# A change to a kernel

A Trainium2 kernel in Tile for eight cores. Each change is traced through the code before it is run; then its result is given, and at the end why.

## The inputs

From the reference program:

~~~python
kernel_name = 'mk_conv_preact_d1_conv_nchw512_d28a3c'
_drawn_inputs = setup_float32
def setup_float32(seed: int = 0):
    np.random.seed(seed)
    _w = jnp.asarray
    def _rec_inputs():
        import jax
        import jax.numpy as jnp
        _gk = jax.random.key(0)
        x = -0.0002928 + 1 * jax.random.normal(jax.random.fold_in(_gk, 1), (4, 512, 64, 32), jnp.float32)
        return x
    x = _rec_inputs()
    def _L0_conv_setup():
        import jax, jax.numpy as jnp
        import numpy as np
        HEADS = 8
        EPS = 1e-05
        def _layernorm(x, gamma, beta):
            mu = jnp.mean(x, axis=-1, keepdims=True)
            var = jnp.var(x, axis=-1, keepdims=True)
            return (x - mu) * jax.lax.rsqrt(var + EPS) * gamma + beta
        key = jax.random.key(0)
        ks = jax.random.split(key, 4)
        dim = 512
        x = jax.random.normal(ks[0], (4, dim, 64, 32), dtype=jnp.float32)
        w_qkv = jax.random.normal(ks[1], (dim, 3 * dim), dtype=jnp.float32) * dim ** (-0.5)
        b_qkv = jnp.zeros((3 * dim,), jnp.float32)
        w_out = jax.random.normal(ks[2], (dim, dim), dtype=jnp.float32) * dim ** (-0.5)
        b_out = jnp.zeros((dim,), jnp.float32)
        gamma1 = jnp.ones((dim,), jnp.float32)
        beta1 = jnp.zeros((dim,), jnp.float32)
        gamma2 = jnp.ones((dim,), jnp.float32)
        beta2 = jnp.zeros((dim,), jnp.float32)
        return {'x': x, 'w_qkv': w_qkv, 'b_qkv': b_qkv, 'w_out': w_out, 'b_out': b_out, 'gamma1': gamma1, 'beta1': beta1, 'gamma2': gamma2, 'beta2': beta2}
    _L0_conv_all = _L0_conv_setup()
    _L0_conv_in = {k: v for k, v in _L0_conv_all.items() if k in ('w_qkv', 'b_qkv', 'w_out', 'b_out', 'gamma1', 'beta1', 'gamma2', 'beta2', )}
    del _L0_conv_all
    return {
        "x": x,
        "L0_conv_w_qkv": _L0_conv_in["w_qkv"],
        "L0_conv_b_qkv": _L0_conv_in["b_qkv"],
        "L0_conv_w_out": _L0_conv_in["w_out"],
        "L0_conv_b_out": _L0_conv_in["b_out"],
        "L0_conv_gamma1": _L0_conv_in["gamma1"],
        "L0_conv_beta1": _L0_conv_in["beta1"],
        "L0_conv_gamma2": _L0_conv_in["gamma2"],
        "L0_conv_beta2": _L0_conv_in["beta2"],
    }
def setup_float32(seed=0):
    import zlib
    import numpy as np
    out = dict(_drawn_inputs(seed))
    spreads = {'L0_conv_b_qkv': (0.0, 0.1),
     'L0_conv_b_out': (0.0, 0.1),
     'L0_conv_gamma1': (1.0, 0.2),
     'L0_conv_beta1': (0.0, 0.1),
     'L0_conv_gamma2': (1.0, 0.2),
     'L0_conv_beta2': (0.0, 0.1)}
    factors = {}
    for name, (base, spread) in spreads.items():
        noise = np.random.default_rng([zlib.crc32(name.encode()), seed]).standard_normal(out[name].shape)
        drawn = base * np.exp(spread * noise) if base else spread * noise
        out[name] = jnp.asarray(drawn.astype(out[name].dtype))
    for name, factor in factors.items():
        out[name] = (out[name] * factor).astype(out[name].dtype)
    return out
def setup_inputs():
    return {k: jnp.asarray(v).astype(jnp.bfloat16) for k, v in setup_float32(0).items()}
~~~

## The kernel

This version passes the check below.

~~~python
import ml_dtypes
import numpy as np
from concourse import bass, mybir
from concourse.replica_groups import get_cc_xor_peer_info
F32 = mybir.dt.float32
BF16 = mybir.dt.bfloat16
ACT = mybir.ActivationFunctionType
OP = mybir.AluOpType
ENG = mybir.EngineType
C = 512
CT = 4
TOK = 1024
DH = 64
NP = 4
KT = 8
NL = 4
LW = TOK // NL
CHUNKS = [(0, 256), (256, 256), (512, 256), (768, 128), (896, 128)]
NC_ = len(CHUNKS)
LAST = NC_ - 1
OUT = [(256, 1280), (512, 1536), (0, 1792), (768, 1152), (896, 1024)]
GROUPS = [list(range(8))]
SCALE = DH ** -0.5
SAFE_LO = 2.0 ** -60
SAFE_HI = 2.0 ** 60
def input_shard_spec():
    return {"x": (("core_a", "core_b"), None, "hbm", None)}
def kernel(tc, ins, outs):
    nc = tc.nc
    out = outs[0]
    x_d = ins["x"][0].rearrange("c f t -> c (f t)")
    out_d = out.rearrange("b (t p) f w -> b p t (f w)", p=128)
    with (
        tc.tile_pool(name="const", bufs=1) as cp,
        tc.tile_pool(name="work", bufs=2) as wp,
        tc.tile_pool(name="pt", bufs=13) as ptp,
        tc.tile_pool(name="sc", bufs=3, space=bass.MemoryType.PSUM) as scp,
        tc.tile_pool(name="acc", bufs=1, space=bass.MemoryType.PSUM) as accp,
        tc.tile_pool(name="tmp", bufs=1, space=bass.MemoryType.PSUM) as tmpp,
    ):
        x_sb = cp.tile([128, CT, TOK], BF16, name="x_sb")
        xh = cp.tile([128, CT, TOK], BF16, name="xh")
        res = x_sb
        wraw = cp.tile([128, CT, 3 * C], BF16, name="wraw")
        wg = cp.tile([128, CT, 3 * C], BF16, name="wg")
        woraw = cp.tile([128, CT, C], BF16, name="woraw")
        spare = wraw[:].rearrange("p t f -> p (t f)")
        wo = spare[:, 0:CT * C].rearrange("p (t f) -> p t f", t=CT)
        vecs = cp.tile([28, 128], BF16, name="vecs")
        vt = cp.tile([128, 28], F32, name="vt")
        vtb = cp.tile([128, 28], BF16, name="vtb")
        bvb = cp.tile([128, C], BF16, name="bvb")
        vbias = cp.tile([128, C], BF16, name="vbias")
        qb = cp.tile([128, NP], F32, name="qb")
        cvec = cp.tile([128, CT], F32, name="cvec")
        ident = cp.tile([128, 128], BF16, name="ident")
        ones = cp.tile([128, 512], BF16, name="ones")
        onec = cp.tile([128, 128], BF16, name="onec")
        gmat = cp.tile([128, 128], F32, name="gmat")
        eps = cp.tile([128, 1], F32, name="eps")
        stat = cp.tile([128, CT, 2], F32, name="stat")
        stat_r = cp.tile([128, CT, 2], F32, name="stat_r")
        NZ = sum(2 * NP * w // 128 for _, w in CHUNKS)
        rzs = cp.tile([128, NZ], F32, name="rzs")
        unsafe = cp.tile([1, 1], F32, name="unsafe")
        unsafe_r = cp.tile([1, 8, 1], F32, name="unsafe_r")
        unsafe_n = cp.tile([1, 1], mybir.dt.int32, name="unsafe_n")
        ks = [[cp.tile([128, TOK], BF16, name=f"k{s}_{p}") for p in range(NP)] for s in "or"]
        vs = [[cp.tile([128, KT, 2, DH + 1], BF16, name=f"v{s}_{p}") for p in range(NP)] for s in "or"]
        qs = [cp.tile([128, TOK], BF16, name=f"q_{p}") for p in range(NP)]
        o_sb = [spare[:, 2048 + 4 * q0:2048 + 4 * (q0 + w)].rearrange("p (i f) -> p i f", f=C) for q0, w in CHUNKS]
        allf = [cp.tile([128, 7, CT, w], BF16, name=f"allf{i}") for i, (_, w) in enumerate(CHUNKS[:LAST])]
        allf.append(cp.tile([128, 4, CT, 2, CHUNKS[LAST][1]], BF16, name="allfl"))
        fin = [cp.tile([128, CT, w], BF16, name=f"fin{i}")[:] for i, (_, w) in enumerate(CHUNKS[:LAST])]
        fin.append(allf[LAST][:, 0, :, 0, :])
        shared = [stat_r[:], unsafe_r[:]] + [t[:] for t in ks[1]] + [t[:] for t in vs[1]] + [t[:] for t in allf]
        nc.scalar.preload_act_table_set("natural_log_exp_and_others")
        with tc.collective(replica_groups=GROUPS, sems=3 + 2 * NP + 2 * LAST + 2, shared_outs=shared) as cc:
            s_stat, s_k0b, s_u, *rest = cc.sems
            s_k, s_v = rest[:NP], rest[NP:2 * NP]
            s_out = rest[2 * NP:]
            def to_sibling(dst, src, sem):
                n = 0
                for arm in tc.SwitchCoreId([ENG.Pool], n=128):
                    peer = get_cc_xor_peer_info(arm.logical, 1)
                    n = peer.peer_dma_mask.bit_count()
                    cc.remote_dma(dst, src, remote_sem=sem, pid=peer.peer_pid,
                                  routing_id=peer.peer_routing_id, dma_engine_mask=peer.peer_dma_mask)
                cc.wait_inc(sem, n, acquire=[dst])
            def far(r):
                return r >= 4
            def arrivals(base, rs):
                return sum(get_cc_xor_peer_info(base + i, i).peer_dma_mask.bit_count() for i in rs)
            def send(arm, dst, src, sem):
                peer = get_cc_xor_peer_info(arm.logical, arm.logical % 8)
                cc.remote_dma(dst, src, remote_sem=sem, pid=peer.peer_pid, routing_id=peer.peer_routing_id,
                              dma_engine_mask=peer.peer_dma_mask)
            def to_rank0(ci, h):
                w = CHUNKS[ci][1]
                ts = slice(2 * h, 2 * h + 2)
                sem = s_out[2 * ci + h]
                for arm in tc.SwitchCoreId([ENG.Pool, ENG.SP], n=128):
                    r = arm.logical % 8
                    if r:
                        send(arm, allf[ci][:, r - 1, ts], fin[ci][:, ts], sem)
                        continue
                    def put_out(i):
                        o = OUT[ci][i % 2]
                        nc.sync.dma_start(out=out_d[i // 2, :, ts, o:o + w], in_=allf[ci][:, i - 1, ts] if i else fin[ci][:, ts])
                    put_out(0)
                    cc.wait_inc(sem, arrivals(arm.logical, range(1, 8)), acquire=[allf[ci][:, :, ts]])
                    for i in range(1, 8):
                        put_out(i)
            def to_rank0_last():
                o, w, dst = OUT[LAST][0], CHUNKS[LAST][1], allf[LAST]
                near_s, far_s = s_out[-2:]
                for arm in tc.SwitchCoreId([ENG.Pool, ENG.SP], n=128):
                    r = arm.logical % 8
                    if r:
                        for t in range(CT):
                            send(arm, dst[:, r // 2, t, r % 2, :], fin[LAST][:, t], far_s if far(r) else near_s)
                        continue
                    for sem, rs in ((near_s, range(1, 4)), (far_s, range(4, 8))):
                        b0, b1 = rs[0] // 2, rs[-1] // 2 + 1
                        cc.wait_inc(sem, CT * arrivals(arm.logical, rs), acquire=[dst[:, b0:b1]])
                        for i in range(b0, b1):
                            nc.sync.dma_start(out=out_d[i, :, :, o:o + 2 * w], in_=dst[:, i].rearrange("p t h q -> p t (h q)"))
            half = nc.sync.partition_id() % 2
            for t in (3, 0, 1, 2):
                nc.scalar.dma_start(out=x_sb[:, t, 0:512], in_=x_d[128 * t:128 * (t + 1), 256:768])
            x_t = x_d.rearrange("(t p) q -> p t q", p=128)
            nc.sync.dma_start(out=x_sb[:, :, 512:768], in_=x_t[:, :, bass.ds(half * 768, 256)])
            nc.sync.dma_start(out=x_sb[:, :, 768:896], in_=x_t[:, :, bass.ds((1 - half) * 640 + 128, 128)])
            nc.sync.dma_start(out=x_sb[:, :, 896:1024], in_=x_t[:, :, bass.ds((1 - half) * 896, 128)])
            wq_d = ins["L0_conv_w_qkv"].rearrange("(t p) f -> p t f", p=128)
            def load_w(j, a, b):
                nc.sync.dma_start(out=wraw[:, :, C * j + a:C * j + b], in_=wq_d[:, :, C * j + a:C * j + b])
            def load_vec(i, name, n0=0):
                nc.gpsimd.dma_start(out=vecs[4 * i:4 * i + 4, :], in_=ins["L0_conv_" + name][n0:n0 + C].rearrange("(t p) -> t p", p=128))
            load_w(1, 0, 128)
            load_w(0, 0, 128)
            grp = np.arange(128) // 16
            nc.gpsimd.dma_start(out=ident[:], in_=nc.inline_tensor(np.eye(128).astype(ml_dtypes.bfloat16), name="ident_c")[:])
            load_vec(0, "gamma1")
            load_vec(1, "beta1")
            load_vec(5, "b_qkv")
            load_vec(2, "gamma2")
            load_vec(3, "beta2")
            load_vec(4, "b_out")
            nc.gpsimd.dma_start(out=gmat[:], in_=nc.inline_tensor(((grp[:, None] == grp[None, :]) / 32.0).astype(np.float32), name="gmat_c")[:])
            nc.vector.memset(ones[:], 1.0)
            nc.vector.memset(onec[:], 1.0 / C)
            nc.vector.memset(eps[:], 1e-5)
            for p in range(NP):
                nc.vector.memset(vs[0][p][:, :, :, DH:DH + 1], 1.0)
            gam1, bet1, gam2, bet2, bo, bq = (vt[:, 4 * i:4 * i + 4] for i in range(6))
            bet1b, bet2b = vtb[:, 4:8], vtb[:, 12:16]
            def tmp_ps(shape=(128, 512), dt=F32):
                return tmpp.tile(list(shape), dt, name="tmp")
            def scale_w(j, p0, p1, eng, ts=range(CT)):
                for t in ts:
                    cs = slice(C * j + 128 * p0, C * j + 128 * p1)
                    if eng is nc.scalar:
                        nc.scalar.activation(wg[:, t, cs], wraw[:, t, cs], ACT.Copy, scale=gam1[:, t:t + 1])
                    else:
                        eng.tensor_scalar(wg[:, t, cs], wraw[:, t, cs], gam1[:, t:t + 1], None, OP.mult)
            def warm(n, mv=None):
                ps = accp.tile([128, 512], F32, name="acc")
                for _ in range(n):
                    nc.tensor.matmul(ps[:], ones[:, 0:128], ones[:] if mv is None else mv, start=True, stop=True)
            with tc.manual_schedule(engines={ENG.PE, ENG.Activation, ENG.DVE, ENG.Pool}):
                bs = wp.tile([128, 3, 4, 6], F32, name="bs", bufs=1)
                junk = xh[:, 0, 0:512]
                part = wp.tile([128, 3, 2], F32, name="part", bufs=1)
                for t in (0, 1, 2):
                    for j in (0, 1):
                        nc.vector.bn_stats(bs[:, t, j, :], x_sb[:, t, 256 * j:256 * (j + 1)])
                for j, cs in enumerate((slice(0, 512), slice(512, 768), slice(768, 1024))):
                    jk = junk[:, 0:cs.stop - cs.start]
                    nc.scalar.activation(jk, x_sb[:, 3, cs], ACT.Copy, scale=1.0 / TOK, accum_out=part[:, j, 0:1])
                    nc.scalar.activation(jk, x_sb[:, 3, cs], ACT.Square, scale=1.0 / 32.0, accum_out=part[:, j, 1:2])
                for t in (0, 1, 2):
                    nc.vector.bn_stats(bs[:, t, 2, :], x_sb[:, t, 512:768])
                for t in (0, 1, 2):
                    nc.vector.bn_stats(bs[:, t, 3, :], x_sb[:, t, 768:1024])
                nc.vector.tensor_tensor(part[:, 0, :], part[:, 0, :], part[:, 1, :], OP.add)
                for t in (0, 1, 2):
                    nc.vector.bn_aggr(stat[:, t, :], bs[:, t])
                nc.vector.tensor_tensor(stat[:, 3, :], part[:, 0, :], part[:, 2, :], OP.add)
                msq = wp.tile([128, 3], F32, name="msq", bufs=1)
                nc.vector.tensor_tensor(msq[:], stat[:, 0:3, 0], stat[:, 0:3, 0], OP.mult)
                nc.vector.tensor_tensor(stat[:, 0:3, 1], stat[:, 0:3, 1], msq[:], OP.add)
                to_sibling(stat_r[:], stat[:], s_stat)
                warm(6, x_sb[:, 2, 0:512])
                pv = tmp_ps((128, 28), BF16)
                nc.tensor.transpose(pv[:, 0:24], vecs[0:24, :], ident[0:24, 0:24])
                nc.vector.tensor_copy(vtb[:, 0:24], pv[:, 0:24])
                for dst in (wraw[:, 0, C + 128:C + 129], wraw[:, 0, 2 * C:2 * C + 1], bvb[:, 0:1], wraw[:, 0, 128:129], woraw[:, 0, 0:1]):
                    nc.vector.tensor_copy(dst, stat[:, 0, 0:1])
                load_w(2, 0, C)
                load_w(1, 128, C)
                nc.sync.dma_start(out=bvb[:], in_=ins["L0_conv_b_qkv"][2 * C:3 * C].unsqueeze(0).partition_broadcast(128))
                load_w(0, 128, C)
                nc.sync.dma_start(out=woraw[:], in_=ins["L0_conv_w_out"].rearrange("(t p) f -> p t f", p=128))
                nc.vector.tensor_copy(vt[:, 0:24], vtb[:, 0:24])
                def prep_bias(p0, p1, ps=None):
                    if ps is None:
                        ps = tmp_ps((128, NP))
                    for m in range(p0, p1):
                        for t in range(CT):
                            nc.tensor.matmul(ps[:, m:m + 1], wraw[:, t, 128 * m:128 * (m + 1)], bet1b[:, t:t + 1], start=t == 0, stop=t == CT - 1)
                    nc.vector.tensor_tensor(qb[:, p0:p1], ps[:, p0:p1], vt[:, 20 + p0:20 + p1], OP.add)
                warm(4)
                scale_w(0, 0, 1, nc.scalar, (0, 1))
                scale_w(1, 0, 1, nc.vector)
                scale_w(0, 0, 1, nc.vector, (2, 3))
                prep_bias(0, 1)
                def centre_mm(j):
                    m = scp.tile([128, 1024], F32, name="sc")
                    for t in range(CT):
                        nc.tensor.matmul(m[:, 0:128], onec[:], wg[:, t, C * j:C * j + 128], start=t == 0, stop=t == CT - 1)
                    return m
                def centre(j, m):
                    nc.vector.tensor_tensor(wg[:, :, C * j:C * j + 128], wg[:, :, C * j:C * j + 128],
                                            m[:, 0:128].unsqueeze(1).to_broadcast([128, CT, 128]), OP.subtract)
                gp = tmp_ps((128, CT, 2))
                nc.tensor.matmul(gp[:].rearrange("p a b -> p (a b)"), gmat[:], stat[:].rearrange("p a b -> p (a b)"), start=True, stop=False)
                k_mean, q_mean = centre_mm(1), centre_mm(0)
                warm(1)
                nc.tensor.matmul(gp[:].rearrange("p a b -> p (a b)"), gmat[:], stat_r[:].rearrange("p a b -> p (a b)"), start=False, stop=True)
                centre(1, k_mean)
                gv = wp.tile([128, CT], F32, name="gv", bufs=1)
                ga = cp.tile([128, CT], F32, name="ga")
                gd = cp.tile([128, CT], F32, name="gd")
                nc.scalar.activation(gv[:], gp[:, :, 0], ACT.Square)
                nc.vector.tensor_tensor(gv[:], gp[:, :, 1], gv[:], OP.subtract)
                centre(0, q_mean)
                nc.scalar.activation(ga[:], gv[:], ACT.Ln, bias=eps[:])
                nc.scalar.activation(ga[:], ga[:], ACT.Exp, scale=-0.5)
                nc.vector.scalar_tensor_tensor(gd[:], gp[:, :, 0], -1.0, ga[:], OP.mult, OP.mult)
                ln = {}
                def ln_tile(j, n):
                    d = ln.setdefault(j, {})
                    if n not in d:
                        d[n] = wp.tile([128, CT, LW], BF16, name=n, bufs=3)
                def ln_gt(j, ts, eng=nc.vector):
                    cs = slice(LW * j, LW * (j + 1))
                    ln_tile(j, "gt")
                    for t in ts:
                        eng.tensor_scalar(ln[j]["gt"][:, t, :], x_sb[:, t, cs], ga[:, t:t + 1], gd[:, t:t + 1], OP.mult, OP.add)
                def ln_g2(j, ts):
                    ln_tile(j, "g2")
                    gt, g2 = ln[j]["gt"], ln[j]["g2"]
                    nc.vector.tensor_tensor(g2[:, ts, :], gt[:, ts, :], gt[:, ts, :], OP.mult)
                def ln_sq(j, t):
                    ln_tile(j, "g2")
                    nc.scalar.activation(ln[j]["g2"][:, t, :], x_sb[:, t, LW * j:LW * (j + 1)], ACT.Square, scale=ga[:, t:t + 1], bias=gd[:, t:t + 1])
                def ln_sum(j):
                    d = ln[j]
                    if j == 0:
                        d["sm"], d["sq"] = tmp_ps((128, LW))[:], scp.tile([128, 1024], F32, name="sc")[:, 0:LW]
                    elif j in (1, 3):
                        ps = scp.tile([128, 1024], F32, name="sc")
                        d["sm"], d["sq"] = ps[:, 0:LW], ps[:, 512:512 + LW]
                    else:
                        ps = tmp_ps((128, 2, LW))
                        d["sm"], d["sq"] = ps[:, 0, :], ps[:, 1, :]
                    for t in (2, 3, 0, 1):
                        nc.tensor.matmul(d["sm"], onec[:], d["gt"][:, t, :], start=t == 2, stop=t == 1)
                    for t in (0, 1, 2, 3):
                        nc.tensor.matmul(d["sq"], onec[:], d["g2"][:, t, :], start=t == 0, stop=t == 3)
                def ln_m2(j):
                    d = ln[j]
                    d["m2"] = wp.tile([128, LW], F32, name="m2")
                    nc.scalar.activation(d["m2"][:], d["sm"], ACT.Square)
                def ln_mu(j):
                    d = ln[j]
                    d["mu"] = wp.tile([128, LW], BF16, name="mu")
                    nc.scalar.activation(d["mu"][:], d["sm"], ACT.Copy)
                def ln_var(j):
                    d = ln[j]
                    nc.vector.tensor_tensor(d["sq"], d["sq"], d["m2"][:], OP.subtract)
                def ln_rstd(j):
                    d = ln[j]
                    d["rr"] = wp.tile([128, LW], BF16, name="rr")
                    nc.scalar.activation(d["sq"], d["sq"], ACT.Ln, bias=eps[:])
                    nc.scalar.activation(d["rr"][:], d["sq"], ACT.Exp, scale=-0.5)
                def kq_mm(j):
                    d = ln[j]
                    d["kq"] = ps = tmp_ps() if j == 3 else (scp if j == 1 else accp).tile([128, 512], F32, name="sc" if j == 1 else "acc")
                    for i, off in ((0, 0), (1, C)):
                        for t in range(CT):
                            nc.tensor.matmul(ps[:, LW * i:LW * (i + 1)], wg[:, t, off:off + 128], d["gt"][:, t, :], start=t == 0, stop=t == CT - 1)
                def kq_evac(j):
                    ps, rr = ln[j]["kq"], ln[j]["rr"]
                    cs = slice(LW * j, LW * (j + 1))
                    nc.vector.tensor_tensor(qs[0][:, cs], ps[:, 0:LW], rr[:], OP.mult)
                    nc.vector.tensor_scalar(qs[0][:, cs], qs[0][:, cs], qb[:, 0:1], None, OP.add)
                    nc.vector.tensor_tensor(ks[0][0][:, cs], ps[:, LW:2 * LW], rr[:], OP.mult)
                    if j % 2 == 1:
                        h = slice(512 * (j // 2), 512 * (j // 2) + 512)
                        to_sibling(ks[1][0][:, h], ks[0][0][:, h], s_k[0] if j == 1 else s_k0b)
                def ln_xc(j):
                    d = ln[j]
                    xc = d["xc"] = wp.tile([128, CT, LW], BF16, name="xc")
                    nc.vector.tensor_tensor(xc[:], d["gt"][:], d["mu"][:].unsqueeze(1).to_broadcast([128, CT, LW]), OP.subtract)
                def ln_xh(j):
                    d = ln[j]
                    for t in range(CT):
                        nc.gpsimd.tensor_tensor(xh[:, t, LW * j:LW * (j + 1)], d["xc"][:, t, :], d["rr"][:], OP.mult)
                def k_piece(p, j, also=None):
                    cs = slice(LW * j, LW * (j + 1))
                    ps = tmp_ps((128, LW + NP))
                    for t in range(CT):
                        nc.tensor.matmul(ps[:, 0:LW], wg[:, t, C + 128 * p:C + 128 * (p + 1)], xh[:, t, cs], start=t == 0, stop=t == CT - 1)
                    if also:
                        also(ps[:, LW:LW + NP])
                    nc.vector.tensor_copy(ks[0][p][:, cs], ps[:, 0:LW])
                    if j == NL - 1:
                        to_sibling(ks[1][p][:], ks[0][p][:], s_k[p])
                def q_piece(p, j):
                    cs = slice(LW * j, LW * (j + 1))
                    ps = tmp_ps((128, LW))
                    for t in range(CT):
                        nc.tensor.matmul(ps[:], wg[:, t, 128 * p:128 * (p + 1)], xh[:, t, cs], start=t == 0, stop=t == CT - 1)
                    nc.vector.tensor_scalar(qs[p][:, cs], ps[:], qb[:, p:p + 1], None, OP.add)
                def v_piece(p, j, ps=None):
                    if ps is None:
                        ps = tmp_ps((128, 2, 2, DH))
                    for i in range(2):
                        tt = 2 * j + i
                        for t in range(CT):
                            nc.tensor.matmul(ps[:, i].rearrange("p h d -> p (h d)"), xh[:, t, 128 * tt:128 * (tt + 1)],
                                             wg[:, t, 2 * C + 128 * p:2 * C + 128 * (p + 1)], start=t == 0, stop=t == CT - 1)
                    for i in range(2):
                        nc.vector.tensor_tensor(vs[0][p][:, 2 * j + i, :, 0:DH], ps[:, i],
                                                vbias[:, 128 * p:128 * (p + 1)].rearrange("p (h d) -> p h d", h=2), OP.add)
                    if j == NL - 1:
                        to_sibling(vs[1][p][:], vs[0][p][:], s_v[p])
                def nunits(c):
                    return 16 * CHUNKS[c][1] // 512
                accs = {}
                hs = [cp.tile([128, w // 128, NP, 6], F32, name=f"hs{c}") for c, (_, w) in enumerate(CHUNKS)]
                pts = {}
                def tiles_of(c, u):
                    n = 512 // CHUNKS[c][1]
                    s, k0 = divmod(n * u, KT)
                    return s, range(k0, k0 + n)
                def qk(n):
                    c, p, u = n
                    q0, w = CHUNKS[c]
                    s, kts = tiles_of(c, u)
                    ps = scp.tile([128, 1024], F32, name="sc")
                    for i, kt in enumerate(kts):
                        for hh in range(2):
                            rows = slice(64 * hh, 64 * hh + 64)
                            nc.tensor.matmul(ps[:, 512 * hh + w * i:512 * hh + w * (i + 1)], ks[s][p][rows, 128 * kt:128 * (kt + 1)],
                                             qs[p][rows, q0:q0 + w], start=True, stop=True)
                    pt = ptp.tile([128, 2, 512], BF16, name="pt")
                    nc.scalar.activation(pt[:].rearrange("p h k -> p (h k)"), ps[:], ACT.Exp, scale=SCALE)
                    pts[n] = pt
                def pv_(n):
                    c, p, u = n
                    q0, w = CHUNKS[c]
                    nq = w // 128
                    s, kts = tiles_of(c, u)
                    last = nunits(c) - 1
                    if u == 0:
                        end = (c, p) == (LAST, NP - 1)
                        accs[c, p] = (scp if end else accp).tile([128, nq, 2, DH + 1], F32, name="sc" if end else "acc")
                    acc, pt = accs[c, p], pts.pop(n)
                    for i, kt in enumerate(kts):
                        for hh in range(2):
                            for qt in range(nq):
                                nc.tensor.matmul(acc[:, qt, hh, :], pt[:, hh, w * i + 128 * qt:w * i + 128 * (qt + 1)],
                                                 vs[s][p][:, kt, hh, :], start=u == 0 and i == 0 and hh == 0 and qt == 0,
                                                 stop=u == last and i == len(kts) - 1, skip_group_check=True)
                    if u == last:
                        z0 = 2 * NP * q0 // 128 + 2 * nq * p
                        rz = rzs[:, z0:z0 + 2 * nq].rearrange("p (q h o) -> p q h o", h=2, o=1)
                        nc.vector.reciprocal(rz, acc[:, :, :, DH:DH + 1])
                        nc.vector.tensor_tensor(
                            o_sb[c][:, :, 128 * p:128 * (p + 1)].rearrange("p q (h d) -> p q h d", h=2),
                            acc[:, :, :, 0:DH], rz.to_broadcast([128, nq, 2, DH]), OP.mult)
                        for i in range(nq):
                            nc.vector.bn_stats(hs[c][:, i, p, :], o_sb[c][:, i, 128 * p:128 * (p + 1)])
                def count_safe():
                    low = wp.tile([128, NZ], F32, name="low", bufs=1)
                    good = wp.tile([128, 1], BF16, name="good", bufs=1)
                    nc.vector.tensor_single_scalar(low[:], rzs[:], SAFE_LO, OP.is_ge)
                    nc.vector.scalar_tensor_tensor(low[:], rzs[:], SAFE_HI, low[:], OP.is_le, OP.mult, accum_out=good[:])
                    return good
                def tell_unsafe(good):
                    ps = tmp_ps((1, 1))
                    nc.tensor.matmul(ps[:], ones[:, 0:1], good[:], start=True, stop=True)
                    nc.vector.tensor_scalar(unsafe[:], ps[:], -1.0, 128.0 * NZ, OP.mult, OP.add)
                    n = cc.remote_dma_broadcast_einops(unsafe_r[:], unsafe[:], remote_sem=s_u, repeat="R p f -> S p R f")
                    cc.wait_inc(s_u, n, acquire=[unsafe_r[:]])
                def finish_chunk(c):
                    q0, w = CHUNKS[c]
                    nq = w // 128
                    osb = o_sb[c]
                    on = wp.tile([128, nq, C], BF16, name="gt", bufs=3)
                    onT = wp.tile([128, CT, w], BF16, name="g2", bufs=3)
                    mv = wp.tile([128, nq, 2], F32, name="mv")
                    rs = wp.tile([128, nq], F32, name="rs")
                    def stats():
                        for i in range(nq):
                            nc.vector.bn_aggr(mv[:, i, :], hs[c][:, i])
                    def norm_ln():
                        nc.scalar.activation(rs[:], mv[:, :, 1], ACT.Ln, bias=eps[:])
                    def norm():
                        nc.scalar.activation(rs[:], rs[:], ACT.Exp, scale=-0.5)
                        for i in range(nq):
                            nc.vector.tensor_scalar(on[:, i, :], osb[:, i, :], mv[:, i, 0:1], rs[:, i:i + 1], OP.subtract, OP.mult)
                    def tr():
                        tp = tmp_ps((128, CT, w), BF16)
                        for i in range(nq):
                            for t in range(CT):
                                nc.tensor.transpose(tp[:, t, 128 * i:128 * (i + 1)], on[:, i, 128 * t:128 * (t + 1)], ident[:])
                        nc.vector.tensor_copy(onT[:], tp[:])
                    def proj(ct0, n):
                        ps = tmp_ps((128, n, w))
                        for i in range(n):
                            for t in range(CT):
                                nc.tensor.matmul(ps[:, i, :], wo[:, t, 128 * (ct0 + i):128 * (ct0 + i + 1)], onT[:, t, :], start=t == 0, stop=t == CT - 1)
                        nc.vector.tensor_tensor(fin[c][:, ct0:ct0 + n, :], ps[:], res[:, ct0:ct0 + n, q0:q0 + w], OP.add)
                        if (ct0 + n) % 2 == 0:
                            to_rank0(c, ct0 // 2)
                    def tail():
                        out_ps = [scp.tile([128, 2, w], F32, name="sc") for _ in range(2)]
                        for h in range(2):
                            for i in range(2):
                                nc.tensor.matmul(out_ps[h][:, i], ident[:], res[:, 2 * h + i, q0:q0 + w], start=i == 0, stop=False, skip_group_check=True)
                        stats()
                        warm(3)
                        norm_ln()
                        good = count_safe()
                        norm()
                        tell_unsafe(good)
                        tp = [accp.tile([128, 2, w], BF16, name="acc"), scp.tile([128, 2, w], BF16, name="sc")]
                        for t in range(CT):
                            nc.tensor.transpose(tp[t // 2][:, t % 2, :], on[:, 0, 128 * t:128 * (t + 1)], ident[:])
                        nc.vector.tensor_copy(onT[:, 0:2, :], tp[0][:])
                        nc.scalar.activation(onT[:, 2:4, :], tp[1][:], ACT.Copy)
                        for h in range(2):
                            for t in range(CT):
                                for i in range(2):
                                    ct = 2 * h + i
                                    nc.tensor.matmul(out_ps[h][:, i], wo[:, t, 128 * ct:128 * (ct + 1)], onT[:, t, :],
                                                     start=False, stop=t == CT - 1, skip_group_check=True)
                        nc.vector.tensor_copy(fin[c][:, 0:2], out_ps[0][:])
                        nc.scalar.activation(fin[c][:, 2:4], out_ps[1][:], ACT.Copy)
                        to_rank0_last()
                    if c == LAST:
                        return [tail]
                    n = 1 if w == 256 else 2
                    return [stats, norm_ln, norm, tr] + [lambda ct=ct: proj(ct, n) for ct in range(0, CT, n)]
                def prep_wo(t):
                    nc.vector.tensor_scalar(wo[:, t, :], woraw[:, t, :], gam2[:, t:t + 1], None, OP.mult)
                def prep_cvec(ps):
                    for m in range(CT):
                        for t in range(CT):
                            nc.tensor.matmul(ps[:, m:m + 1], woraw[:, t, 128 * m:128 * (m + 1)], bet2b[:, t:t + 1], start=t == 0, stop=t == CT - 1)
                    nc.vector.tensor_tensor(cvec[:], ps, bo, OP.add)
                    nc.vector.tensor_tensor(cvec[:], cvec[:], bet1, OP.add)
                def prep_res(t, j):
                    cs = slice(LW * j, LW * (j + 1))
                    xg = wp.tile([128, LW], BF16, name="xg")
                    nc.gpsimd.tensor_scalar(xg[:], xh[:, t, cs], gam1[:, t:t + 1], cvec[:, t:t + 1], OP.mult, OP.add)
                    nc.gpsimd.tensor_tensor(res[:, t, cs], xg[:], x_sb[:, t, cs], OP.add)
                def vbias_mm():
                    ps = tmp_ps()
                    for t in range(CT):
                        nc.tensor.matmul(ps[:], bet1b[:, t:t + 1].to_broadcast([128, 128]), wraw[:, t, 2 * C:3 * C], start=t == 0, stop=t == CT - 1)
                    return ps
                ln_gt(2, range(CT), nc.gpsimd)
                scale_w(2, 0, 1, nc.gpsimd)
                ln_gt(0, (2, 3, 0, 1))
                for t in range(2):
                    ln_sq(0, t)
                ln_g2(0, slice(2, 4))
                warm(6)
                ln_sum(0)
                ln_sq(2, 0)
                ln_m2(0)
                kq_mm(0)
                ln_gt(1, (2, 3))
                ln_sq(1, 0)
                ln_var(0)
                ln_rstd(0)
                ln_gt(1, (0, 1))
                ln_g2(1, slice(1, 4))
                ln_sum(1)
                ln_mu(0)
                ln_m2(1)
                kq_mm(1)
                kq_evac(0)
                ln_var(1)
                ln_rstd(1)
                ln_mu(1)
                ln_g2(2, slice(1, 4))
                qk((0, 0, 0))
                ln_sum(2)
                ln_xc(0)
                ln_xh(0)
                scale_w(1, 1, NP, nc.gpsimd, (0,))
                kq_evac(1)
                ln_m2(2)
                ln_mu(2)
                qk((1, 0, 0))
                ln_var(2)
                ln_rstd(2)
                qk((0, 0, 1))
                kq_mm(2)
                ln_xc(1)
                ln_xh(1)
                ln_xc(2)
                ln_xh(2)
                qk((1, 0, 1))
                vb = vbias_mm()
                kq_evac(2)
                ln_gt(3, range(CT))
                ln_g2(3, slice(0, 4))
                nc.vector.tensor_tensor(vbias[:], vb[:], bvb[:], OP.add)
                qk((2, 0, 0))
                qk((0, 0, 2))
                ln_sum(3)
                ln_m2(3)
                ln_mu(3)
                qk((1, 0, 2))
                ln_var(3)
                kq_mm(3)
                ln_rstd(3)
                ln_xc(3)
                qk((2, 0, 1))
                scale_w(1, 1, NP, nc.vector, (1, 2, 3))
                kq_evac(3)
                ln_xh(3)
                qk((2, 0, 2))
                qk((0, 0, 3))
                v_piece(0, 0, accp.tile([128, 2, 2, DH], F32, name="acc"))
                v_piece(0, 1, accp.tile([128, 2, 2, DH], F32, name="acc"))
                head = [(0, 0, 0), (0, 0, 1), (1, 0, 0), (1, 0, 1), (0, 0, 2), (1, 0, 2), (2, 0, 0), (2, 0, 1), (2, 0, 2), (0, 0, 3)]
                order = [(1, 0, 3), (2, 0, 3)] + [(c, 0, u) for c in range(3) for u in range(4, 8)]
                order += [(c, p, u) for p in range(1, NP) for c in range(3) for u in range(8)]
                order += [(c, p, u) for c in (3, 4) for p in range(NP) for u in range(4)]
                pv_order = [(c, p, u) for p in range(NP) for c in range(3) for u in range(8)]
                pv_order += [(c, p, u) for c in (3, 4) for p in range(NP) for u in range(4)]
                nb = (len(order) + 1) // 2
                done = set(head)
                fill = {}
                first, mid = {}, {}
                load = {}
                def put(j, f, cost=1):
                    while load.get(j, 0) + cost > 1:
                        j += 1
                    load[j] = load.get(j, 0) + cost
                    fill.setdefault(j, []).append(f)
                    return j
                for i in range(4):
                    put(i, lambda i=i: scale_w(2, 1, NP, nc.vector, (i,)), 0)
                    put(i + 2, lambda i=i: scale_w(0, 1, NP, nc.vector, (i,)), 0)
                put(0, lambda: v_piece(0, 2))
                put(1, lambda: v_piece(0, 3))
                also = {(1, 1): lambda ps: prep_bias(1, NP, ps), (2, 3): prep_cvec}
                for p in range(1, NP):
                    b = 8 + 12 * (p - 1)
                    seq = [lambda i=i, p=p: k_piece(p, i, also.get((p, i))) for i in range(NL)]
                    seq += [lambda i=i, p=p: v_piece(p, i) for i in range(NL)]
                    seq.insert(4 if p == 1 else 5, lambda p=p: q_piece(p, 0))
                    start, step = (2, 1) if p == 1 else (b - 10, 10 / 9)
                    if p == 1:
                        put(10, lambda: q_piece(1, 1))
                    for i, f in enumerate(seq):
                        put(int(start + step * i), f)
                    for i in range(1 + (p == 1), 3):
                        put(b + 4 * i - 3, lambda i=i, p=p: q_piece(p, i))
                for t in range(CT):
                    put(19 + t, lambda t=t: prep_wo(t), 0)
                for i in range(CT * NL):
                    put(20 + i, lambda i=i: prep_res(i % CT, i // CT), 0)
                for p in range(NP):
                    put(32 + p, lambda p=p: q_piece(p, 3))
                k = 0
                for j in range(nb + 40):
                    if k == len(pv_order) and j >= nb and not fill and not first:
                        break
                    avail = set(done)
                    for f in first.pop(j, []):
                        f()
                    for i, n in enumerate(order[2 * j:2 * j + 2]):
                        qk(n)
                        done.add(n)
                        if i == 0:
                            for f in mid.pop(j, []):
                                f()
                    fs = fill.pop(j, [])
                    for f in fs:
                        f()
                    lag = len(done) - k
                    m = 3 if lag > 4 and (load.get(j, 0) == 0 or j > nb - 24) else 2
                    ended = False
                    for _ in range(m):
                        if not ended and k < len(pv_order) and pv_order[k] in (avail if j < nb else done):
                            c, p, u = pv_order[k]
                            pv_(pv_order[k])
                            k += 1
                            ended = u == nunits(c) - 1
                            if p == NP - 1 and u == nunits(c) - 1:
                                if c < NC_ - 1:
                                    st_, nl, nm, tr, *pj = finish_chunk(c)
                                    st_()
                                    mid.setdefault(j + 1, []).append(nl)
                                    first.setdefault(j + 2, []).append(nm)
                                    jj = put(j + 3, tr, 0.9)
                                    for g in pj:
                                        jj = put(jj + 1, g)
                                else:
                                    for g in finish_chunk(c):
                                        g()
                with nc.allow_low_precision("count of rows"):
                    nc.vector.tensor_reduce(unsafe_n[:], unsafe_r[:].rearrange("p r f -> p (r f)"), mybir.AxisListType.X, OP.add)
        def attend_shifted(at):
            cols = bass.ds(at, 128)
            qt = wp.tile([128, NP, 128], BF16, name="xc")
            o = wp.tile([128, C], BF16, name="gt", bufs=3)
            for p in range(NP):
                mx = wp.tile([128, 2, 2], F32, name="mx")
                nm = wp.tile([128, 2], BF16, name="nm")
                row = wp.tile([1, 256], BF16, name="row")
                nc.vector.tensor_copy(qt[:, p, :], qs[p][:, cols])
                for hh in range(2):
                    rows = slice(64 * hh, 64 * hh + 64)
                    for s in range(2):
                        ps = scp.tile([128, 1024], F32, name="sc")
                        for i in range(2):
                            nc.tensor.matmul(ps[:, 512 * i:512 * (i + 1)], qt[rows, p, :], ks[s][p][rows, 512 * i:512 * (i + 1)], start=True, stop=True)
                        nc.vector.reduce_max(mx[:, hh, s:s + 1], ps[:], axis=mybir.AxisListType.X)
                nc.vector.tensor_tensor(mx[:, :, 0], mx[:, :, 0], mx[:, :, 1], OP.max)
                nc.vector.tensor_scalar(nm[:], mx[:, :, 0], -1.0, None, OP.mult)
                ps = tmp_ps((1, 256))
                for hh in range(2):
                    nc.tensor.matmul(ps[:, 128 * hh:128 * (hh + 1)], nm[:, hh:hh + 1], ident[:], start=True, stop=True)
                nc.vector.tensor_copy(row[:], ps[:])
                acc = accp.tile([128, 2, DH + 1], F32, name="acc")
                for u in range(4):
                    s, k0 = divmod(4 * u, KT)
                    ps = scp.tile([128, 1024], F32, name="sc")
                    for hh in range(2):
                        rows = slice(64 * hh, 64 * hh + 64)
                        for i in range(4):
                            dst = ps[:, 512 * hh + 128 * i:512 * hh + 128 * (i + 1)]
                            nc.tensor.matmul(dst, ks[s][p][rows, 128 * (k0 + i):128 * (k0 + i + 1)], qt[rows, p, :], start=True, stop=False)
                            nc.tensor.matmul(dst, ones[0:1, 0:128], row[:, 128 * hh:128 * (hh + 1)], start=False, stop=True)
                    pt = ptp.tile([128, 2, 512], BF16, name="pt")
                    nc.scalar.activation(pt[:].rearrange("p h k -> p (h k)"), ps[:], ACT.Exp, scale=SCALE)
                    for i in range(4):
                        for hh in range(2):
                            nc.tensor.matmul(acc[:, hh, :], pt[:, hh, 128 * i:128 * (i + 1)], vs[s][p][:, k0 + i, hh, :],
                                             start=u == 0 and i == 0 and hh == 0, stop=u == 3 and i == 3, skip_group_check=True)
                rz = wp.tile([128, 2, 1], F32, name="rz")
                nc.vector.reciprocal(rz[:], acc[:, :, DH:DH + 1])
                nc.vector.tensor_tensor(o[:, 128 * p:128 * (p + 1)].rearrange("p (h d) -> p h d", h=2),
                                        acc[:, :, 0:DH], rz[:].to_broadcast([128, 2, DH]), OP.mult)
            bs = wp.tile([128, 6], F32, name="bs2", bufs=4)
            mv = wp.tile([128, 2], F32, name="mv")
            rs = wp.tile([128, 1], F32, name="rs")
            on = wp.tile([128, C], BF16, name="g2", bufs=3)
            onT = wp.tile([128, CT, 128], BF16, name="xc")
            nc.vector.bn_stats(bs[:], o[:])
            nc.vector.bn_aggr(mv[:], bs[:])
            nc.scalar.activation(rs[:], mv[:, 1:2], ACT.Ln, bias=eps[:])
            nc.scalar.activation(rs[:], rs[:], ACT.Exp, scale=-0.5)
            nc.vector.tensor_scalar(on[:], o[:], mv[:, 0:1], rs[:], OP.subtract, OP.mult)
            tp = tmp_ps((128, CT, 128), BF16)
            for t in range(CT):
                nc.tensor.transpose(tp[:, t, :], on[:, 128 * t:128 * (t + 1)], ident[:])
            nc.vector.tensor_copy(onT[:], tp[:])
            ps = tmp_ps((128, CT, 128))
            for ct in range(CT):
                for t in range(CT):
                    nc.tensor.matmul(ps[:, ct, :], wo[:, t, 128 * ct:128 * (ct + 1)], onT[:, t, :], start=t == 0, stop=t == CT - 1)
            nc.vector.tensor_tensor(xh[:, :, cols], ps[:], res[:, :, cols], OP.add)
        any_unsafe = nc.values_load(unsafe_n[:], engines=[ENG.PE, ENG.Activation, ENG.DVE, ENG.Pool, ENG.SP],
                                    skip_runtime_bounds_check_because="a count that only selects a branch")
        with tc.If(any_unsafe > 0, preferred_fallthrough_block=False):
            with tc.For_i(0, TOK, 128) as at:
                attend_shifted(at)
            with tc.collective(replica_groups=GROUPS, sems=1, shared_outs=[t[:] for t in allf]) as cc2:
                (s_a,) = cc2.sems
                for arm in tc.SwitchCoreId([ENG.Pool], n=128):
                    r = arm.logical % 8
                    base = arm.logical - r
                    if r:
                        peer = get_cc_xor_peer_info(arm.logical, r)
                        for ci, (q0, w) in enumerate(CHUNKS):
                            for t in range(CT):
                                dst = allf[ci][:, r - 1, t, :] if ci < LAST else allf[ci][:, r // 2, t, r % 2, :]
                                cc2.remote_dma(dst, xh[:, t, q0:q0 + w], remote_sem=s_a, pid=peer.peer_pid,
                                               routing_id=peer.peer_routing_id, dma_engine_mask=peer.peer_dma_mask)
                        continue
                    cc2.wait_entry_barrier(synchronizes=[])
                    n = sum(get_cc_xor_peer_info(base + i, i).peer_dma_mask.bit_count() for i in range(1, 8))
                    cc2.wait_inc(s_a, n * NC_ * CT, acquire=[t[:] for t in allf])
                    for ci, (q0, w) in enumerate(CHUNKS):
                        for i in range(8):
                            o = OUT[ci][i % 2]
                            if not i:
                                src = xh[:, :, q0:q0 + w]
                            elif ci < LAST:
                                src = allf[ci][:, i - 1]
                            else:
                                src = allf[ci][:, i // 2, :, i % 2, :]
                            nc.gpsimd.dma_start(out=out_d[i // 2, :, :, o:o + w], in_=src)
~~~

## The check

Each version is built for the chip and then run in the instruction-level simulator with its race detector on. The run must end, and the outputs must be finite and agree with the reference within bounds. A version can fail by a data race, a semaphore race, a deadlock, NaN or inf, wrong values, a read of memory that it has not written, or a refusal by the build. The simulator fills memory that was never written with NaN and refuses most reads of bytes that still belong to an earlier tile. Tile gives a tile its slot at its first write; tiles of one tag take their slots in the order in which the code first writes them, while other ready work may be reordered; a deadlock over slots is found when the kernel is built.

## Change 1, to the kernel above

~~~diff
--- before.py
+++ after.py
@@ -538,11 +538,8 @@
                 kq_evac(3)
                 ln_xh(3)
                 qk((2, 0, 2))
-                qk((0, 0, 3))
-                v_piece(0, 0, accp.tile([128, 2, 2, DH], F32, name="acc"))
-                v_piece(0, 1, accp.tile([128, 2, 2, DH], F32, name="acc"))
-                head = [(0, 0, 0), (0, 0, 1), (1, 0, 0), (1, 0, 1), (0, 0, 2), (1, 0, 2), (2, 0, 0), (2, 0, 1), (2, 0, 2), (0, 0, 3)]
-                order = [(1, 0, 3), (2, 0, 3)] + [(c, 0, u) for c in range(3) for u in range(4, 8)]
+                head = [(0, 0, 0), (0, 0, 1), (1, 0, 0), (1, 0, 1), (0, 0, 2), (1, 0, 2), (2, 0, 0), (2, 0, 1), (2, 0, 2)]
+                order = [(0, 0, 3), (1, 0, 3), (2, 0, 3)] + [(c, 0, u) for c in range(3) for u in range(4, 8)]
                 order += [(c, p, u) for p in range(1, NP) for c in range(3) for u in range(8)]
                 order += [(c, p, u) for c in (3, 4) for p in range(NP) for u in range(4)]
                 pv_order = [(c, p, u) for p in range(NP) for c in range(3) for u in range(8)]
@@ -561,7 +558,9 @@
                 for i in range(4):
                     put(i, lambda i=i: scale_w(2, 1, NP, nc.vector, (i,)), 0)
                     put(i + 2, lambda i=i: scale_w(0, 1, NP, nc.vector, (i,)), 0)
-                put(0, lambda: v_piece(0, 2))
+                mid[0] = [lambda: v_piece(0, 0, accp.tile([128, 2, 2, DH], F32, name="acc"))]
+                put(0, lambda: v_piece(0, 1, accp.tile([128, 2, 2, DH], F32, name="acc")))
+                mid[1] = [lambda: v_piece(0, 2)]
                 put(1, lambda: v_piece(0, 3))
                 also = {(1, 1): lambda ps: prep_bias(1, NP, ps), (2, 3): prep_cvec}
                 for p in range(1, NP):
~~~

### Trace

1. Hunks. Hunk 1 removes the early `qk((0, 0, 3))` and the two early `v_piece(0, 0/1, accp.tile(...))`. It takes (0,0,3) out of `head` and puts it first in `order`. This touches tags "sc", "pt" and "acc", plus `vs[0][0]`. Hunk 2 places v_piece(0,0) in `mid[0]`, v_piece(0,1) in fill[0], and v_piece(0,2) in `mid[1]` (tag "tmp"). v_piece(0,3) stays in fill[1].

2. Counts. `head` goes from 10 to 9, and `order` from 2+12+72+32=118 to 119. Both sums are 128, equal to `pv_order` (96+32), so no unit is lost or repeated. `nb` goes from 59 to 60, and trip 59 issues a single qk.

3. Are the names ready? `first, mid = {}, {}` and `put` stand above the new lines. Trip 0 pops `mid[0]` after its first qk and trip 1 pops `mid[1]`. Later additions use `setdefault(j + 1, ...)`, so nothing overwrites these entries.

4. Is V written before it is read? Trip 0 runs qk(0,0,3), v_piece(0,0), qk(1,0,3), scale_w, v_piece(0,1), then pv_. load[0]=1 gives m=2: pv_(0,0,0) reads kt 0,1 and pv_(0,0,1) reads kt 2,3. v_piece writes tt=2j+i, so those four tiles are written. Trip 1 writes tt 4,5 (mid) and 6,7 (fill), then pv_(0,0,2) and pv_(0,0,3) read kt 4..7. (0,0,3) is in `avail` at trip 1 because trip 0 did it. The DH column comes from the early memset. The sibling send still follows v_piece(0,3), after all four pieces, and before u=4 reads `vs[1][0]`.

5. Inputs of the moved work: qk(0,0,3) reads `ks[0][0]` columns 768:1024, written by `kq_evac(3)`, still earlier. v_piece reads `xh`, `wg` and `vbias`, all produced above.

6. Single "acc" slot: its previous holder is kq_mm(2), evacuated by `kq_evac(2)`. Then come v_piece(0,0), v_piece(0,1) and the pv_ accumulator, in code order. PE's v_piece(0,1) waits for DVE's v_piece(0,0) add, and DVE has only that add ahead of its scale_w. No cycle forms. v_piece(0,2) and v_piece(0,3) use "tmp" in turn, after kq_mm(3)'s tile was evacuated. The Trainium skill's PSUM page forbids two engines on one bank × quadrant at once; matmul followed by add on one tile is a tracked dependency.

7. Does "pt" with `bufs=13` still hold the live tiles? After the qk of trip j, 11+2j are done. Trip 0: 11 live, k=2. Trip 1: 11, k=4. Trip 2: `avail` ends at (0,0,4), so only one pv_ runs: k=5, 10 left. Trip 3: 12 live, k=7. Trip 4: 12 live, (0,0,7) ends the group: k=8, 11 left. Trip 5: 13 live, k=10. From then on k=2j and the peak is 13. The old peak was 12.

8. Can it reach 14? Fills occupy every trip 0..38, so m=2 until j>36. Pairs stay aligned with groups of eight, so `ended` cuts nothing. From trip 37 m=3 gives 3+3+2 per group and the count falls. Groups of four go 3+1 in two trips, which holds it. The peak is exactly 13 slots. Each new exp needs a slot whose pv_ stands earlier in PE order, so this closes without a cycle.

9. `mid` is popped only inside the qk loop, so a norm_ln scheduled at j≥60 would be lost. k: 72 at trip 36, 80 at 39, 88 at 42, 96 at 45, 112 at 53. The last norm_ln lands in mid[54], which has a qk. Chunk 3's tr and projections land at 57, 58 and 59; tail runs at 61. All is one trip later than before, and `nb + 40` covers it.

10. Deadlines: every qk now falls in the same trip or one later, so k_piece and q_piece still precede it. pv_ is never earlier, so v_pieces for p≥1 hold.

11. `o_sb` overlays `wraw`. Chunk 0's first write (elements 2048..3071, wraw t=1 columns 512 and up) moves from trip 3 to trip 4. scale_w(2) for t=1 reads at trip 1. Chunk 1 writes at trip 8, after scale_w(0) t=2 at trip 4 and prep_bias at trip 3. Safe.

12. Weighing: no fault was found. The tightest point is "pt" at 13 of 13, closed by pv_ of trip j-1 preceding the qk of trip j. The riskiest new read is pv_(0,0,1) on kt 2,3, closed by `put(0, lambda: v_piece(0, 1, ...))` running before the pv_ loop. The forecast is a pass.

Verdict before the run: it passes the check (chance of passing: 92 in 100).

### Result

The version passed the check.

## Why change 1 passed

A near version read memory that it had not written, or went out of bounds:

~~~text
concourse.bass_interp.WorkerFailure: Worker process crashed during simulation: 1 (exit code 1), 2 (exit code 1), 3 (exit code 1), 4 (exit code 1), 5 (exit code 1), 6 (exit code 1), 7 (exit code 1), 8 (exit code 1)
Worker 1 raised RuntimeError: Attempt to read data for sbuf tensor q_1_152 (id: 46) accessed memory that's uninitialized
(The other workers' errors are in this exception's `raised`, and on stderr.)
~~~

From that version to this one:

~~~diff
--- before.py
+++ after.py
@@ -539,10 +539,6 @@
                 ln_xh(3)
                 qk((2, 0, 2))
-                qk((0, 0, 3))
-                v_piece(0, 0, accp.tile([128, 2, 2, DH], F32, name="acc"))
-                qk((1, 0, 3))
-                v_piece(0, 1, accp.tile([128, 2, 2, DH], F32, name="acc"))
-                head = [(0, 0, 0), (0, 0, 1), (1, 0, 0), (1, 0, 1), (0, 0, 2), (1, 0, 2), (2, 0, 0), (2, 0, 1), (2, 0, 2), (0, 0, 3), (1, 0, 3)]
-                order = [(2, 0, 3)] + [(c, 0, u) for c in range(3) for u in range(4, 8)]
+                head = [(0, 0, 0), (0, 0, 1), (1, 0, 0), (1, 0, 1), (0, 0, 2), (1, 0, 2), (2, 0, 0), (2, 0, 1), (2, 0, 2)]
+                order = [(0, 0, 3), (1, 0, 3), (2, 0, 3)] + [(c, 0, u) for c in range(3) for u in range(4, 8)]
                 order += [(c, p, u) for p in range(1, NP) for c in range(3) for u in range(8)]
                 order += [(c, p, u) for c in (3, 4) for p in range(NP) for u in range(4)]
@@ -563,5 +559,7 @@
                     put(i, lambda i=i: scale_w(2, 1, NP, nc.vector, (i,)), 0)
                     put(i + 2, lambda i=i: scale_w(0, 1, NP, nc.vector, (i,)), 0)
-                put(0, lambda: v_piece(0, 2))
+                mid[0] = [lambda: v_piece(0, 0, accp.tile([128, 2, 2, DH], F32, name="acc"))]
+                put(0, lambda: v_piece(0, 1, accp.tile([128, 2, 2, DH], F32, name="acc")))
+                mid[1] = [lambda: v_piece(0, 2)]
                 put(1, lambda: v_piece(0, 3))
                 also = {(1, 1): lambda ps: prep_bias(1, NP, ps), (2, 3): prep_cvec}
~~~

The easiest break was a score unit running before its `q_piece`. `head` moves the whole schedule: removing an entry from `head` and adding it to `order` delays later units.

In the near version `order` began with only `(2, 0, 3)`. One entry plus twelve put (0,1,0) at index 13, the second qk of trip 6. `put` places `q_piece(1, 0)` in trip 6, and the loop calls `qk(n)` before `fs = fill.pop(j, [])`. So that qk read `qs[1]` columns 0:256 unwritten. The message names q_1_152 as uninitialized; it names no instruction, but the code leaves this qk as the first reader, since it is the first p=1 unit in PE's written order and `q_piece(1, 0)` stands after it.

Here `order = [(0, 0, 3), (1, 0, 3), (2, 0, 3)] + ...` puts (0,1,0) at index 15, trip 7, after trip 6's fill. The second piece also holds: (1,1,0) is at index 23, trip 11, and `q_piece(1, 1)` fills trip 10. For p=2, `q_piece(2, 0)` lands in trip 18 and (0,2,0) runs in trip 19. For p=3 the trips are 29 and 31.

The version before the change had index 14, also trip 7, so it was protected too. The rule comes from the loop's order, and the message confirms it.

On a chip. No chip run of this version is shown, and a pass in the simulator leaves that open.

The trace in hindsight. The forecast was right. Step 10 decided it: "every qk now falls in the same trip or one later", since each old index in `order` rises by one while the later fills stay put. It gave no trip numbers for `q_piece`, the deadline that the near version missed.
Step 6 is false in "DVE has only that add": `v_piece` issues two adds, one per `i in range(2)`, and both precede the next tile's wait, so no cycle follows.
The other counts recompute: 119 entries, 60 trips, "pt" peak 13 against 12 before, tail in trip 61. The pass also settles, for the build, the doubt about 13 of 13 "pt" slots.

To carry over. When units move between a list issued early and a list consumed two per trip, recompute the trip of each group's first unit and compare it with the trip of the fill that writes its operand, remembering that fills run after that trip's qk calls.
